# A change to a kernel

A Trainium2 kernel in raw Bass for eight cores. Each change is traced through the code before it is run; then its result is given, and at the end why.

## The inputs

From the reference program:

~~~python
kernel_name = 'mk_macaron_d2_jaxref_r8_d034b1'
~~~

The reference program's inputs, by name, type and shape, before any split over the cores:

~~~text
L0_attn_x: float32 [8, 256, 128]
L0_attn_Wqkv: float32 [384, 128]
L0_attn_Wproj: float32 [128, 128]
L0_attn_bproj: float32 [128]
L0_ffn_norm_g: float32 [128]
L0_ffn_norm_b: float32 [128]
L0_ffn_slot_g: float32 [128]
L0_ffn_slot_b: float32 [128]
L0_ffn_scale: float32 [1]
L0_ffn_slot_embeds: float32 [16, 64, 128]
L0_ffn_Wg: float32 [16, 128, 256]
L0_ffn_bg: float32 [16, 256]
L0_ffn_Wu: float32 [16, 128, 256]
L0_ffn_bu: float32 [16, 256]
L0_ffn_Wd: float32 [16, 256, 128]
L0_ffn_bd: float32 [16, 128]
L1_attn_Wq: float32 [128, 128]
L1_attn_Wk: float32 [128, 128]
L1_attn_Wv: float32 [128, 128]
L1_attn_Wo: float32 [128, 128]
L1_attn_bo: float32 [128]
L1_attn_proj: float32 [16, 32, 8]
L1_ffn_w1_w: float32 [512, 128]
L1_ffn_w1_s: float32 [512]
L1_ffn_w2_w: float32 [512, 128]
L1_ffn_w2_s: float32 [512]
L1_ffn_h1_w: float32 [512, 512]
L1_ffn_h1_s: float32 [512]
L1_ffn_h2_w: float32 [512, 512]
L1_ffn_h2_s: float32 [512]
L1_ffn_w3_w: float32 [128, 512]
L1_ffn_w3_s: float32 [128]
~~~

## The kernel

This version passes the check below. Parts that the changes do not touch are left out, as marked.

~~~python
from contextlib import ExitStack
import concourse.bass as bass
import concourse.mybir as mybir
import numpy as np
ALU = mybir.AluOpType
ACT = mybir.ActivationFunctionType
F32 = mybir.dt.float32
F32R = mybir.dt.float32r
BF16 = mybir.dt.bfloat16
I32 = mybir.dt.int32
U16 = mybir.dt.uint16
AX_X = mybir.AxisListType.X
AX_XY = mybir.AxisListType.XY
P = 128
CORES, SEQ, D = 8, 256, 128
PER = SEQ // P
EXPERTS, SLOTS, FE = 16, 64, 256
NSLOT = EXPERTS * SLOTS
ST = NSLOT // P
# ... lines 20 to 25 left out
HEADS, HD = 16, 8
FEAT = 32
HF = HEADS * FEAT
FG = HF // P
HG = HEADS // FG
QK_BANKS = (0, 1)
X_BANK = {"la": (6, 7), "f0": (0, 1), "fa": (4, 5)}
NORM_BANK = (3, 0)
KEY_ORDER = (1, 0)
PHI_BANK = ((0, 1), (4, 5))
VA = HG * HD + HG
HID = 512
HK = HID // P
# ... lines 39 to 43 left out
ATT_EPS = 1e-6
QK_SCALE = HD ** -0.5
MIXTURE_TILES = 14592
SLOT_BANK = ((2, 6), (3, 7))
DISP_BANK = (4, 5, 6, 4)
SUM_BANK = (7, 5, 7, 5)
ROWS_BY = ("PPAA", "VVAA")
# ... lines 51 to 57 stand in the diff
MOE_TOTALS = dict(
    LN_TOTALS, zt0=1, zt1=1, affine=1, z_full=1, logits=BANKS_L, max_s=BANKS_L, exp=ST, rz=1, disp_turned=BANKS_L,
    disp_a=BANKS_L // 2, disp_b=BANKS_L // 2, slots=BANKS_L, slots_t=BANKS_L, max_part=PER, max_turned=1, negmax_n=1, shifted=BANKS_L,
    comb=BANKS_L, gate_up=ST, biased=ST, gelu=ST // 2, hmid=ST // 2, hturned=ST, hmid_t=ST, down=ST // 2, eout=ST // 2, combined=PER, zcol=PER)
# ... lines 62 to 64 left out
TOTALS = {"m1": MOE_TOTALS, "f1": FFN_TOTALS}
# ... lines 66 to 73 left out
N_EARLY = columns(EARLY, (("ident", P), ("norm_g", 1), ("norm_b", 1), ("slot_g", 1), ("slot_b", 1), ("scale", 1)))
N_LATE = columns(LATE, (("wqkv", 3 * D), ("wproj", D), ("headmask", D), ("bproj", D), ("bo", D), ("fw", 4 * D),
                        ("wqk_rows", 2 * D), ("proj_bd", HF), ("featmask", VA), ("ffn_s", 4 * HK), ("w3_s", D), ("headcols", HEADS)))
def as32(ap):
    return ap.bitcast(F32)
def build(nc, ins, out):
    with ExitStack() as ctx:
        def sb(name, shape, dtype=F32, scope=ctx):
            return scope.enter_context(nc.sbuf_tensor(name, shape, dtype))
        sems = {}
        def sem(name):
            stage, _, what = name.partition("_")
            if stage in ("m0", "m1", "f0", "f1") and what != "x":
                name = f"{stage[0]}_{what}"
            if name not in sems:
                sems[name] = ctx.enter_context(nc.semaphore(name))
            return sems[name]
# ... lines 91 to 93 left out
        def reached(name, value):
            return sem(name), value + earlier(name)
# ... lines 96 to 100 left out
                return self.sem, 1
        first = sb("first", [P, TOKENS + N_EARLY])
        x = first[:, 0:TOKENS].rearrange("p (i d) -> p i d", i=PER)
        early = first[:, TOKENS:]
# ... lines 105 to 110 stand in the diff
        z = {st: sb(f"z_{st}", [P, PER, D]) for st in STAGES}
        bn = {st: sb(f"bn_{st}", [P, PER, 6]) for st in STAGES}
        mom = {st: sb(f"mom_{st}", [P, PER, 2]) for st in STAGES}
        var = {st: sb(f"var_{st}", [P, PER]) for st in STAGES}
        rstd = {st: sb(f"rstd_{st}", [P, PER]) for st in STAGES}
        x_bias = sb("x_bias", [P, 2, PER, D])
        w3_half = sb("w3_half", [P, D])
        den_rows = sb("den_rows", [1, P + D + HEADS])
        qk_feat = sb("qk_feat", [P, 2, HF])
# ... lines 120 to 130 left out
        zt = sb("zt", [P, SEQ], F32, moe)
# ... lines 132 to 134 left out
        disp_t = sb("disp_t", [P, ST, SEQ], F32, moe)
        disp = sb("disp", [P, BANKS_L, PER, 2 * P], F32, moe)
        comb = sb("comb", [P, ST, SEQ], F32, moe)
# ... lines 138 to 140 left out
        max_part = sb("max_part", [P, SEQ], F32, moe)
# ... lines 142 to 144 left out
        hmid_t = sb("hmid_t", [P, ST, FE], F32, moe)
        eout = sb("eout", [P, ST, D + 2], F32, moe)
        zcol = sb("zcol", [P, PER], F32, moe)
# ... lines 148 to 156 stand in the diff
        la_o = sb("la_o", [P, PER, D], F32, la)
# ... lines 158 to 164 stand in the diff
        fa_phi = sb("fa_phi", [P, 4, HF], F32, fav)
        fa_phit = sb("fa_phit", [P, PER, FG, P], F32, fav)
        fa_v = sb("fa_v", [P, PER, FG, VA], F32, fav)
        fa_eps = sb("fa_eps", [P, P], F32, fav)
        fa_kv = sb("fa_kv", [P, FG, VA], F32, fav)
        fa_den = sb("fa_den", [P, PER, HEADS], F32, fav)
        fa_o = sb("fa_o", [P, PER, D], F32, fav)
        fa_ot = sb("fa_ot", [P, SEQ], F32, fav)
        fav.close()
# ... lines 174 to 180 left out
        fz_hi = sb("fz_hi", [P, SEQ], F32R, ffn)
        fz_lo = sb("fz_lo", [P, SEQ], F32R, ffn)
# ... lines 183 to 188 left out
        ps = ctx.enter_context(nc.psum_tensor("ps", [P, 8, 512], F32))
        block = ctx.enter_context(nc.Block())
        def half(i):
            return slice(i * P, i * P + P)
        def lt(name):
            return late[:, LATE[name]]
# ... lines 195 to 202 left out
        SH = ST // 2
# ... lines 204 to 206 left out
        def _(sp):
# ... lines 208 to 214 left out
            sp.dma_start(late[:], ins["late"]).then_inc(sem("ld_late"), 16)
# ... lines 216 to 221 left out
        def _(pool):
            def reciprocal_deviation(st):
                for i in range(PER):
                    pool.wait_ge(*reached(f"{st}_var", i + 1))
                    pool.tensor_tensor(rstd[st][:, i:i + 1], var[st][:, i:i + 1], half_power[:, 0:1], ALU.pow).then_inc(sem(f"{st}_rstd"), 1)
            def affine_rows(st):
# ... lines 228 to 231 left out
                pool.wait_ge(*reached(f"{st}_z", PER))
                pool.tensor_tensor(z_gained[:], z[st][:], gain, ALU.mult).then_inc(sem(f"{st}_affine"), 1)
                pool.wait_ge(*reached(f"{st}_affine", 1))
                pool.tensor_tensor(z_full[:], z_gained[:], bias, ALU.add).then_inc(sem(f"{st}_z_full"), 1)
            def with_bias(st, k, name):
                pool.wait_ge(sem(f"{BEFORE[st]}_x"), PER)
                if k == 0:
                    pool.wait_ge(sem("ld_late"), 16)
# ... lines 240 to 242 left out
            pool.memset(den_rows[:, 0:P], 1.0).then_inc(sem("den_rows"), 1)
            pool.memset(den_rows[:, P:P + D], 0.0).then_inc(sem("den_rows"), 1)
            pool.memset(den_rows[:, P + D:], ATT_EPS).then_inc(sem("den_rows"), 1)
# ... lines 246 to 257 left out
            pool.tensor_tensor(rstd["m0"][:], var["m0"][:], half_power[:, 0:PER], ALU.pow).then_inc(sem("m0_rstd"), PER)
# ... lines 259 to 261 left out
            pool.wait_ge(sem("ld_late"), 16)
# ... lines 263 to 273 left out
            rows = fa_phi[:, 0, :].rearrange("p (h m) -> p h m", m=FEAT)
            pool.tensor_tensor(rows, rows, fa_shift[:, 0, :].unsqueeze(2).broadcast_to([P, HEADS, FEAT]), ALU.subtract).then_inc(sem("fa_subP"), 1)
            reciprocal_deviation("f1")
        @block.tensor
        def _(pe):
            def turn(dst, src):
                return pe.transpose(dst, src, ident)
# ... lines 281 to 289 left out
            def turn_tokens(st, banks):
                for i in range(PER):
                    pe.wait_ge(*reached(f"{st}_z", i + 1))
                    turn(ps[:, banks[i], 0:P], z[st][:, i, :])\
                        .then_inc(sem(f"{st}_zturned"), 1)
            def turn_slot_rows(h):
                for j in range(SH):
                    who = ROWS_BY[h][j]
                    pe.wait_ge(sem(f"slot_norm{who}{h}"), ROWS_BY[h][:j + 1].count(who))
                    mm = turn(ps[:, SLOT_BANK[h][j // 2], half(j % 2)], slot_rows[:, h * SH + j, :])
                    if j % 2:
                        mm.then_inc(sem("slot_turned"), 1)
            def moe_tensor(st):
# ... lines 303 to 317 left out
                for k in range(BANKS_L):
# ... lines 319 to 322 left out
                    if st == "m1" and k < 2:
                        pe.wait_ge(sem("qk_feat"), k + 1)
                    for h in range(2):
                        t = 2 * k + h
                        mm = pe.matmul(ps[:, k, h * SEQ:h * SEQ + SEQ], slot_t[:, half(t)], zt[:],
                                       start=h == 0, stop=False, skip_group_check=True)
                    mm.then_inc(sem(f"{st}_logits"), 1)
                def dispatch_ready(k):
                    pe.wait_ge(*reached(f"{st}_disp_b" if k < 2 else f"{st}_disp_a", k % 2 + 1))
                def turn_dispatch(k):
# ... lines 333 to 335 left out
                    for i in range(PER):
                        for h in range(2):
                            mm = turn(ps[:, DISP_BANK[k], i * SEQ + h * P:i * SEQ + h * P + P], disp_t[:, 2 * k + h, half(i)])
                    mm.then_inc(sem(f"{st}_disp_turned"), 1)
                def slots(k):
# ... lines 341 to 345 left out
                    for i in range(PER):
                        mm = pe.matmul(ps[:, SUM_BANK[k], 0:2 * P], z_full[:, i, :], disp[:, k, i, :], start=i == 0, stop=i == PER - 1)
                    mm.then_inc(sem(f"{st}_slots"), 1)
# ... lines 349 to 356 left out
                for i in range(PER):
                    mm = turn(ps[:, 6, half(i)], max_part[:, half(i)])
                mm.then_inc(sem(f"{st}_max_turned"), 1)
                slots(3)
                def shift():
# ... lines 362 to 364 left out
                    for k in range(BANKS_L):
                        for i in range(PER):
                            mm = pe.matmul(ps[:, k, :].rearrange("p (h i n) -> p i h n", h=2, i=PER)[:, i],
# ... lines 368 to 370 left out
                        mm.then_inc(sem(f"{st}_shifted"), 1)
                def gate_and_up(t):
# ... lines 373 to 378 left out
                    for e in range(2):
                        mm = pe.matmul(ps[e * SLOTS:e * SLOTS + SLOTS, 4 + t % HALF_T, :], slots_t[:, t * P + e * SLOTS:t * P + e * SLOTS + SLOTS],
                                       w_up[:, t, e * 2 * FE:e * 2 * FE + 2 * FE], start=True, stop=True)
                    mm.then_inc(sem(f"{st}_gate_up"), 1)
                def turn_hidden(t):
# ... lines 384 to 388 left out
                    for f in range(2):
                        mm = turn(ps[:, t % HALF_T, half(f)], hmid[:, t, half(f)])
                    mm.then_inc(sem(f"{st}_hturned"), 1)
                def down(t):
# ... lines 393 to 402 left out
                    for f in range(2):
                        for e in range(2):
                            rows = slice(e * SLOTS, e * SLOTS + SLOTS)
                            at = e * 2 * D + f * D
                            mm = pe.matmul(ps[rows, bank, half(t % 2)], hmid_t[:, t, f * P + e * SLOTS:f * P + e * SLOTS + SLOTS],
                                           w_down[:, t, at:at + D], start=f == 0, stop=f == 1, skip_group_check=True)
                    if t % 2:
                        mm.then_inc(sem(f"{st}_down"), 1)
                def combine(t, i):
                    pe.wait_ge(*reached(f"{st}_eout", t // 2 + 1))
                    mm = pe.matmul(ps[:, 6 + i, 0:D + 1], comb[:, t, half(i)], eout[:, t, 0:D + 1], start=t == 0, stop=t == ST - 1)
                    if t == ST - 1:
                        mm.then_inc(sem(f"{st}_combined"), 1)
# ... lines 416 to 420 left out
                    turn_hidden(t)
                for t in range(HALF_T):
                    down(t)
# ... lines 424 to 430 stand in the diff
                for t in range(HALF_T, ST):
                    down(t)
                for pair in ((4, 5), (6, 7)):
                    for i in range(PER):
                        for t in pair:
                            combine(t, i)
# ... lines 437 to 461 stand in the diff
                mm.then_inc(sem(f"{st}_kv_sums"), 1)
                features_of(0)
                pe.wait_ge(sem(f"{st}_qfeat"), 1)
                pe.wait_ge(sem(f"{st}_kv"), 2)
                for i in range(PER):
                    pe.matmul(ps[:, 4 + i, 0:D + HEADS], la_feat[:, 1, half(i)], la_kv[:], start=False, stop=True, skip_group_check=True)\
                        .then_inc(sem(f"{st}_sums"), 1)
                keep_clock(1, WARM["la_sums"])
# ... lines 470 to 472 left out
                for i in range(PER):
                    pe.wait_ge(sem(f"{st}_o"), i + 1)
                    turn(ps[:, 2 + i, 0:P], la_o[:, i, :]).then_inc(sem(f"{st}_oturned"), 1)
                for i in range(PER):
                    pe.wait_ge(sem(f"{st}_ot"), i + 1)
                    pe.matmul(ps[:, X_BANK[st][i], 0:D], la_ot[:, half(i)], lt("wproj"), start=False, stop=True, skip_group_check=True)\
                        .then_inc(sem(f"{st}_projected"), 1)
                features_of(1)
                keep_clock(2, WARM[st])
            def ffn_tensor(st):
                def network(exact):
# ... lines 484 to 494 left out
                    for layer in range(2):
                        def product(k, part, o):
                            at = (W12, H1)[layer] + k * HID + o * P
                            return pe.matmul(ps[:, 4 * layer + o, 0:SEQ], w[:, at:at + P], view(part[:, layer, k, :]),
                                             start=k == 0 and part is act_hi, stop=k == HK - 1 and part is act_lo, skip_group_check=True)
                        first = ((0, "hi"), (0, "lo"), (1, "hi")) if layer == 0 else ((0, "hi"), (1, "hi"), (0, "lo"))
                        for k, name in first + ((1, "lo"), (2, "hi"), (2, "lo")):
# ... lines 502 to 506 left out
                            if st == "f0" and layer == 1 and name == "hi" and k in (1, 2):
                                pe.wait_ge(*reached(f"{st}_whole1", k))
                                residual(st, k - 1, x[:, k - 1, :])
                        pe.wait_ge(*reached(f"{st}_hi{layer}", HK))
                        pe.wait_ge(*reached(f"{st}_lo{layer}", HK))
                        for o in range(HK):
# ... lines 513 to 518 stand in the diff
                with pe.If(any_low != 0):
                    network(False)
# ... lines 521 to 527 stand in the diff
                        mm = pe.matmul(ps[:, i, 0:D], act_whole[:, 2, k, half(i)], ffw[:, H2 + k * D:H2 + k * D + D],
                                       start=k == 0 and st == "f1", stop=k == HK - 1, skip_group_check=True)
                        if k == HK - 1:
                            mm.then_inc(sem(f"{st}_last"), 1)
                if st != "f1":
                    keep_clock(2, WARM[st])
# ... lines 534 to 542 stand in the diff
                        for r in range(2):
                            at = i * P + r * 64
# ... lines 545 to 565 stand in the diff
                    pe.matmul(ps[:, 2, 0:FG * VA], fa_eps[:], va[:, i, :], start=i == 0, stop=False, skip_group_check=True)
                for n, i in enumerate(KEY_ORDER):
                    pe.wait_ge(sem(f"{st}_exp"), n + 1)
                    for g in range(FG):
                        for r in range(2):
                            at = g * P + r * 64
                            mm = pe.matmul(ps[r * 64:r * 64 + 64, 2, g * VA:g * VA + VA], fa_phi[:, i, at:at + 64],
                                           fa_v[:, i, g, :], start=False, stop=n == PER - 1, skip_group_check=True)
                mm.then_inc(sem(f"{st}_kv_sums"), 1)
                for i in range(PER):
                    pe.wait_ge(sem(f"{st}_exp"), PER + i + 1)
                    for g in range(FG):
                        mm = turn(ps[:, PHI_BANK[i][g // 2], half(g % 2)], fa_phi[:, PER + i, half(g)])
                        if g % 2:
                            mm.then_inc(sem(f"{st}_phi_turned"), 1)
                pe.wait_ge(sem(f"{st}_kv"), 1)
                for i in range(PER):
                    for side in range(2):
                        pe.wait_ge(sem(f"{st}_phit{side}"), i + 1)
                    for g in range(FG):
                        for r in range(2):
                            mm = pe.matmul(ps[r * 64:r * 64 + 64, 6 + i, g * VA:g * VA + VA], fa_phit[:, i, g, r * 64:r * 64 + 64], fa_kv[:, g, :],
                                           start=True, stop=True)
                    mm.then_inc(sem(f"{st}_sums"), 1)
# ... lines 590 to 593 left out
                for i in range(PER):
                    pe.wait_ge(sem(f"{st}_o"), i + 1)
                    turn(ps[:, i, 0:P], fa_o[:, i, :]).then_inc(sem(f"{st}_oturned"), 1)
                for i in range(PER):
                    pe.wait_ge(sem(f"{st}_ot"), i + 1)
                    pe.matmul(ps[:, X_BANK[st][i], 0:D], fa_ot[:, half(i)], fw[:, 3 * D:4 * D], start=False, stop=True, skip_group_check=True)\
                        .then_inc(sem(f"{st}_projected"), 1)
# ... lines 601 to 604 left out
        def _(act):
# ... lines 606 to 611 left out
            def keep_rows(st, i):
                before = BEFORE[st]
                act.wait_ge(*reached(f"{st}_z", i + 1))
                act.copy(x[:, i, :], ps[:, X_BANK[before][i], 0:D]).then_inc(sem(f"{before}_x"), 1)
            def moe_scalar(st):
# ... lines 617 to 622 left out
                def dispatch(k):
                    act.wait_ge(*reached(f"{st}_disp_turned", k + 1))
                    act.copy(disp[:, k].rearrange("p i n -> p (i n)"), ps[:, DISP_BANK[k], :]).then_inc(sem(f"{st}_disp_a"), 1)
                def slots_out(k):
                    act.wait_ge(*reached(f"{st}_slots", k + 1))
                    act.copy(slots_t[:, 2 * k * P:2 * k * P + 2 * P], ps[:, SUM_BANK[k], 0:2 * P]).then_inc(sem(f"{st}_slots_t"), 1)
                def combine_weights(k):
                    act.wait_ge(*reached(f"{st}_shifted", k + 1))
                    act.activation(comb[:, 2 * k:2 * k + 2, :].rearrange("p t n -> p (t n)"), ps[:, k, :], ACT.Exp).then_inc(sem(f"{st}_comb"), 1)
                if st == "m0":
# ... lines 633 to 635 left out
                    act.copy(ident_r[:], ident).then_inc(sem("ident_r"), 1)
# ... lines 637 to 641 left out
                def slots_turned_out(h):
                    act.wait_ge(sem("slot_turned"), 2 * h + 1)
                    act.activation(slot_t[:, h * 512:h * 512 + 2 * P], ps[:, SLOT_BANK[h][0], 0:2 * P], ACT.Identity,
                                   bias=slot_col[:, 1:2], scale=slot_col[:, 0:1]).then_inc(sem("slot_tA"), 1)
                def tokens_out(i):
                    act.wait_ge(*reached(f"{st}_zturned", i + 1))
                    act.activation(zt[:, half(i)], ps[:, 4 + i, 0:P], ACT.Identity, bias=early_col("norm_b"), scale=early_col("norm_g"))\
                        .then_inc(sem(f"{st}_zt{i}"), 1)
# ... lines 650 to 677 left out
                def hidden_out(t):
                    act.wait_ge(*reached(f"{st}_hturned", t + 1))
                    act.copy(hmid_t[:, t, :], ps[:, t % HALF_T, 0:FE]).then_inc(sem(f"{st}_hmid_t"), 1)
                gelu(0)
                gelu(2)
                if st == "m1":
# ... lines 684 to 689 left out
                if st == "m1":
# ... lines 691 to 693 left out
                if st == "m1":
                    for u in range(2, CHECKS):
                        low_halves(u)
                if st == "m1":
                    act.preload_act_table(ACT.Silu)
# ... lines 699 to 714 stand in the diff
                features_of(0)
                for i in range(PER):
                    act.wait_ge(sem(f"{st}_oturned"), i + 1)
# ... lines 718 to 723 stand in the diff
                    act.wait_ge(*reached(f"{st}_zturned", i + 1))
                    act.copy(fz_hi[:, half(i)], ps[:, 6 + i, 0:P]).then_inc(sem(f"{st}_zhi"), 1)
                scales = lt("ffn_s")
                def silu(o):
                    act.wait_ge(*reached(f"{st}_gate", o + 1))
                    act.activation(silu_out[:, o, :], ps[:, o, 0:SEQ], ACT.Silu, scale=scales[:, o:o + 1]).then_inc(sem(f"{st}_silu"), 1)
                def rounded(o):
                    act.wait_ge(*reached(f"{st}_mixed", o + 1))
                    act.copy(act_hi[:, 0, o, :], act_whole[:, 0, o, :]).then_inc(sem(f"{st}_hi0"), 1)
# ... lines 733 to 738 left out
                act.preload_act_table(ACT.Gelu)
                for layer in range(2):
                    for o in range(HK):
                        act.wait_ge(*reached(f"{st}_hidden{layer}", o + 1))
                        scale = scales[:, (2 + layer) * HK + o:(2 + layer) * HK + o + 1]
                        if layer == 0:
# ... lines 745 to 763 stand in the diff
                        act.wait_ge(*((sem(f"{st}_subP"), 1) if a == 0 else (sem(f"{st}_sub"), a)))
                        act.activation(fa_phi[:, a, :], fa_phi[:, a, :], ACT.Exp, scale=rstd[st][:, a % PER:a % PER + 1]).then_inc(sem(f"{st}_exp"), 1)
                for i in range(PER):
                    act.wait_ge(sem(f"{st}_rstd"), i + 1)
                act.wait_ge(sem(f"{st}_vrows"), 1)
                for i in range(PER):
                    act.mul(fa_v[:, i, :, 0:HG * HD], ps[:, 1, half(i)].rearrange("p (g d) -> p g d", g=FG), rstd[st][:, i:i + 1])\
                        .then_inc(sem(f"{st}_v"), 1)
                exponentials(KEY_ORDER)
                exponentials(range(PER, 2 * PER))
                for i in range(PER):
                    act.wait_ge(sem(f"{st}_phi_turned"), 2 * i + 1)
                    act.activation(fa_phit[:, i, 0:FG // 2].rearrange("p g n -> p (g n)"), ps[:, PHI_BANK[i][0], 0:2 * P], ACT.Identity, bias=fa_eps[:, 0:1])\
                        .then_inc(sem(f"{st}_phit0"), 1)
                act.preload_act_table(ACT.Silu)
                for i in range(PER):
                    act.wait_ge(sem(f"{st}_oturned"), i + 1)
                    act.copy(fa_ot[:, half(i)], ps[:, i, 0:P]).then_inc(sem(f"{st}_ot"), 1)
            for st in STAGES:
                {"m": moe_scalar, "l": linear_attention_scalar, "f": ffn_scalar}[st[0]](st) if st != "fa" else favor_scalar(st)
            act.wait_ge(sem("f1_x"), PER)
# ... lines 785 to 798 stand in the diff
                for i in range(PER):
                    dve.wait_ge(*(rows_ready(st, i)))
                    dve.bn_stats(bn[st][:, i, :], rows_of_x(st, i)).then_inc(*go.step())
# ... lines 802 to 812 stand in the diff
            def first_moments():
                go = Steps("m0_moments")
                dve.wait_ge(sem("ld_first"), 16)
                for i in range(PER):
                    dve.bn_stats(bn["m0"][:, i, :], x[:, i, :]).then_inc(*go.step())
                for i in range(PER):
                    dve.wait_ge(go.sem, i + 1)
                    dve.bn_aggr(mom["m0"][:, i, :], bn["m0"][:, i, :]).then_inc(*go.step())
                dve.wait_ge(go.sem, go.n)
                dve.tensor_scalar(var["m0"][:], mom["m0"][:, :, 1], 1.0 + LN_EPS, LN_EPS * LN_EPS, ALU.mult, ALU.add).then_inc(sem("m0_var"), PER)
# ... lines 823 to 826 left out
            def slot_moments(h):
# ... lines 828 to 832 left out
                dve.tensor_scalar(slot_r[:, 0, cut], slot_stat[:, cut, 1], LN_EPS, None, ALU.add).then_inc(sem("slot_var"), 1)
            def slots_turned_out(h):
                dve.wait_ge(sem("slot_turned"), 2 * h + 2)
                dve.wait_ge(sem("slot_col"), 2)
                dve.tensor_scalar(slot_t[:, h * 512 + 2 * P:h * 512 + 512], ps[:, SLOT_BANK[h][1], 0:2 * P], slot_col[:, 0:1], slot_col[:, 1:2],
                                  ALU.mult, ALU.add).then_inc(sem("slot_tV"), 1)
            def token_out(st, i):
                dve.wait_ge(*reached(f"{st}_zturned", i + 1))
                dve.tensor_scalar(zt[:, half(i)], ps[:, 4 + i, 0:P], early_col("norm_g"), early_col("norm_b"), ALU.mult, ALU.add)\
                    .then_inc(sem(f"{st}_zt{i}"), 1)
# ... lines 843 to 856 left out
            def slot_columns():
                dve.wait_ge(sem("ld_first"), 16)
                for k, name in enumerate(("slot_g", "slot_b")):
                    dve.tensor_tensor(slot_col[:, k:k + 1], early_col(name), early_col("scale"), ALU.mult).then_inc(sem("slot_col"), 1)
            def moe_vector(st):
                if st == "m0":
# ... lines 863 to 869 left out
                    scaled(st)
# ... lines 871 to 873 left out
                    slot_shift(1)
                    slot_norms(1)
                    logit_maximum(st, 0)
# ... lines 877 to 883 stand in the diff
                    token_out(st, 1)
                    for k in range(BANKS_L):
                        logit_maximum(st, k)
# ... lines 887 to 890 left out
                for i in range(PER):
                    dve.tensor_reduce(max_part[:, half(i)], ps[:, 0:BANKS_L, :].rearrange("p k (h i n) -> p i n k h", h=2, i=PER)[:, i],
# ... lines 893 to 895 left out
                dve.tensor_reduce(negmax_n[:], ps[:, 6, 0:SEQ].rearrange("p (i s) -> p i s", i=PER), AX_X, ALU.max, negate=True)\
# ... lines 897 to 903 left out
                def mix(t):
                    dve.wait_ge(*reached(f"{st}_gelu", t // 2 + 1))
                    at = t % HALF_T
                    dve.tensor_tensor(hmid[:, t:t + 2, :], gate_up_of(t, 2, slice(FE, 2 * FE)), gate[:, at:at + 2, :], ALU.mult).then_inc(sem(f"{st}_hmid"), 1)
                def experts_out(t):
                    dve.wait_ge(*reached(f"{st}_down", t // 2 + 1))
                    dve.tensor_tensor(eout[:, t:t + 2, 0:D], ps[:, 4 + t // 2 % 2, 0:2 * D].rearrange("p (t d) -> p t d", t=2),
                                      w_down[:, t:t + 2, DOWN_BIAS:], ALU.add).then_inc(sem(f"{st}_eout"), 1)
# ... lines 912 to 921 left out
                if st == "m1":
# ... lines 923 to 926 left out
                if st == "m1":
# ... lines 928 to 931 left out
                if st == "m1":
                    dve.wait_ge(sem("la_x"), PER)
                for i in range(PER):
                    dve.wait_ge(*reached(f"{st}_combined", i + 1))
                    dve.reciprocal(zcol[:, i:i + 1], ps[:, 6 + i, D:D + 1]).then_inc(sem(f"{st}_zcol"), 1)
# ... lines 937 to 961 stand in the diff
                for i in range(PER):
                    dve.wait_ge(sem(f"{st}_divide"), i + 1)
                    dve.tensor_tensor(la_o[:, i, :].rearrange("p (h d) -> p h d", d=HD), ps[:, 4 + i, 0:D].rearrange("p (h d) -> p h d", d=HD),
                                      la_den[:, i, :].unsqueeze(2).broadcast_to([P, HEADS, HD]), ALU.mult).then_inc(sem(f"{st}_o"), 1)
            def ffn_vector(st):
                def low(layer, o, ready):
                    dve.wait_ge(*reached(f"{st}_hi{layer}", o + 1))
                    dve.wait_ge(*reached(f"{st}_{ready}", o + 1))
                    dve.tensor_tensor(act_lo[:, layer, o, :], act_whole[:, layer, o, :], as32(act_hi[:, layer, o, :]), ALU.subtract)\
                        .then_inc(sem(f"{st}_lo{layer}"), 1)
                normalise(st)
                scaled(st)
                for i in range(PER):
                    dve.wait_ge(*reached(f"{st}_zhi", i + 1))
                    dve.tensor_tensor(fz_lo[:, half(i)], ps[:, 6 + i, 0:P], as32(fz_hi[:, half(i)]), ALU.subtract).then_inc(sem(f"{st}_zlo"), 1)
                scales = lt("ffn_s")
                for o in range(HK):
                    dve.wait_ge(*reached(f"{st}_up", o + 1))
                    dve.wait_ge(*reached(f"{st}_silu", o + 1))
                    dve.scalar_tensor_tensor(act_whole[:, 0, o, :], ps[:, 4 + o, 0:SEQ], scales[:, HK + o:HK + o + 1], silu_out[:, o, :],
                                             ALU.mult, ALU.mult).then_inc(sem(f"{st}_mixed"), 1)
                    if o >= 1:
                        low(0, o - 1, "mixed")
# ... lines 985 to 992 stand in the diff
                    low(1, o, "whole1")
                if st == "f1":
                    dve.wait_ge(sem("fa_x"), PER)
                for i in range(PER if st == "f1" else 0):
                    dve.wait_ge(*reached(f"{st}_last", i + 1))
                    dve.tensor_tensor(x[:, i, :], ps[:, i, 0:D], x[:, i, :], ALU.add).then_inc(sem(f"{st}_x"), 1)
            def favor_vector(st):
                def by_head(ap):
                    return ap.rearrange("p (h m) -> p h m", m=FEAT)
                def maximum(a):
                    dve.wait_ge(sem(f"{st}_xw"), a + 1)
                    dve.tensor_reduce(fa_max[:, a, :], by_head(ps[:, 4 + a, :]), AX_X, ALU.max).then_inc(sem(f"{st}_max"), 1)
                def shift(a):
# ... lines 1006 to 1008 left out
                    dve.wait_ge(sem(f"{st}_rstd"), i + 1)
                    dve.scalar_tensor_tensor(fa_shift[:, a, :], ps[:, NORM_BANK[a // PER], i * HEADS:i * HEADS + HEADS], rstd[st][:, i:i + 1],
                                             fa_max[:, a, :], ALU.mult, ALU.add).then_inc(sem(f"{st}_shift"), 1)
                def subtract(a):
                    dve.wait_ge(sem(f"{st}_shift"), a + 1)
# ... lines 1014 to 1021 stand in the diff
                shift(1)
                subtract(1)
                for step in (maximum, shift, subtract):
# ... lines 1025 to 1027 left out
                dve.tensor_tensor(fa_kv[:], ps[:, 2, 0:FG * VA].rearrange("p (g v) -> p g v", g=FG), lt("featmask").unsqueeze(1).broadcast_to([P, FG, VA]),
                                  ALU.mult).then_inc(sem(f"{st}_kv"), 1)
# ... lines 1030 to 1032 left out
                for i in range(PER):
                    dve.wait_ge(sem(f"{st}_phi_turned"), 2 * i + 2)
                    dve.tensor_scalar(fa_phit[:, i, FG // 2:].rearrange("p g n -> p (g n)"), ps[:, PHI_BANK[i][1], 0:2 * P], ATT_EPS, None, ALU.add)\
                        .then_inc(sem(f"{st}_phit1"), 1)
                for i in range(PER):
                    dve.wait_ge(sem(f"{st}_sums"), i + 1)
                    dve.tensor_scalar(den[i], sums[i][:, :, HG * HD:], ATT_EPS * FEAT, None, ALU.add).then_inc(*go.step())
# ... lines 1040 to 1042 left out
                    dve.tensor_tensor(fa_o[:, i, :].rearrange("p (g h d) -> p g h d", g=FG, h=HG),
                                      sums[i][:, :, 0:HG * HD].rearrange("p g (h d) -> p g h d", h=HG),
                                      den[i].unsqueeze(3).broadcast_to([P, FG, HG, HD]), ALU.mult).then_inc(sem(f"{st}_o"), 1)
            for st in STAGES:
                {"m": moe_vector, "l": linear_attention_vector, "f": ffn_vector}[st[0]](st) if st != "fa" else favor_vector(st)
def arrange(a):
# ... lines 1049 to 1052 left out
    rows = lambda m, k: np.ascontiguousarray(m.reshape(k, P, -1).transpose(1, 0, 2).reshape(P, -1))
# ... lines 1054 to 1084 left out
def kernel(**inputs):
# ... lines 1086 to 1091 left out
    tokens = a["L0_attn_x"].reshape(CORES, PER, P, D).transpose(0, 2, 1, 3).reshape(CORES, P, TOKENS)
# ... lines 1093 to 1098 left out
~~~

## The check

Each version is built for the chip and then run in the instruction-level simulator with its race detector on. The run must end, and the outputs must be finite and agree with the reference within bounds. A version can fail by a data race, a semaphore race, a deadlock, NaN or inf, wrong values, a read of memory that it has not written, or a refusal by the build. The simulator fills memory that was never written with NaN and refuses most reads of bytes that still belong to an earlier tile. The race detector takes semaphore waits and drains, with what follows from them, as order. Queue order serves between TensorE's matmuls and transposes, except in the row-tile case below; on another engine it does not order a compute instruction's write after an earlier compute instruction's read, whatever the distance. It also counts as data races, when nothing orders them, two engines on one PSUM bank and 32-partition quadrant, reads included; two matmuls from different row tiles of one tiling mode into one bank and quadrant; and two Pool instructions in which different Q7 cores both read or both write the same 16 partitions, the cores being counted from each operand's start partition. A wait on an engine's compute instruction covers its earlier compute instructions. Most reads of SBUF or PSUM bytes last written under another tensor's name are refused, padding included.

## Change 1, to the kernel above

~~~diff
--- before.py
+++ after.py
@@ -51,7 +51,7 @@
 TOKENS = PER * D
 CHECKS = 4
 HALF_T = ST // 2
-WARM = {"start": 4, "tokens": 4, "rows": 2, "slots": 2, "m0": 3, "la_sums": 2, "la": 4, "m1": 3, "f0": 4, "fa_sums": 2, "fa": 9}
+WARM = {"start": 4, "tokens": 4, "rows": 2, "slots": 2, "m0": 0, "la_sums": 2, "la": 4, "m1": 2, "f0": 1, "fa_sums": 2, "fa": 9}
 STAGES = ("m0", "la", "m1", "f0", "fa", "f1")
 BEFORE = dict(zip(STAGES, ("ld",) + STAGES[:-1]))
 LN_TOTALS = dict(moments=2 * PER, var=PER, rstd=PER, z=PER, zturned=PER)
@@ -105,6 +105,7 @@
         late = sb("late", [P, N_LATE])
         ident = early[:, EARLY["ident"]]
         ident_r = sb("ident_r", [P, P], F32R)
+        centre = sb("centre", [P, P])
         norm_rows = sb("norm_rows", [P, 2 * D])
         half_power = sb("half_power", [P, ST // 2])
         zeros = sb("zeros", [P, 512])
@@ -148,9 +149,10 @@
         moe.close()
         la = ExitStack()
         la_zt = sb("la_zt", [P, SEQ], F32, la)
+        la_xt = sb("la_xt", [P, SEQ], F32, la)
         la_v = sb("la_v", [P, PER, D + 2], F32, la)
         la_exp = sb("la_exp", [P, 2, SEQ], F32, la)
-        la_min = sb("la_min", [P, 2, SEQ], F32, la)
+        la_relu = sb("la_relu", [P, 2, SEQ], F32, la)
         la_feat = sb("la_feat", [P, 2, SEQ], F32, la)
         la_kv = sb("la_kv", [P, D + HEADS], F32, la)
         la_den = sb("la_den", [P, PER, HEADS], F32, la)
@@ -158,7 +160,7 @@
         la_ot = sb("la_ot", [P, SEQ], F32, la)
         la.close()
         fav = ExitStack()
-        fa_zt = sb("fa_zt", [P, SEQ], F32, fav)
+        fa_xt = sb("fa_xt", [P, SEQ], F32, fav)
         fa_sq = sb("fa_sq", [P, 2, SEQ], F32, fav)
         fa_max = sb("fa_max", [P, 4, HEADS], F32, fav)
         fa_shift = sb("fa_shift", [P, 4, HEADS], F32, fav)
@@ -424,7 +426,7 @@
                 for t in range(HALF_T, ST):
                     turn_hidden(t)
                 if st == "m0":
-                    pe.wait_ge(sem("twos"), 1)
+                    pe.wait_ge(sem("filled"), 1)
                 for t in range(HALF_T):
                     for i in range(PER):
                         combine(t, i)
@@ -437,25 +439,38 @@
                     if st == "m1" and pair[0] == 4:
                         pe.wait_ge(sem("inexact_max"), 1)
                         turn(ps[0:1, 4, 0:P], inexact_max[:, 0:1]).then_inc(sem("inexact_turned"), 1)
+                if st == "m0":
+                    pe.wait_ge(sem("ld_late"), 16)
+                    pe.wait_ge(sem("filled"), 2)
+                    pe.matmul(ps[:, 1, 0:2 * D], centre[:], lt("wqkv")[:, D:3 * D], start=True, stop=True).then_inc(sem("centred"), 1)
+                else:
+                    pe.matmul(ps[:, 3, 0:3 * D], centre[:], lt("fw")[:, 0:3 * D], start=True, stop=True).then_inc(sem("centred"), 1)
                 keep_clock_long(2, WARM[st])
             def linear_attention_tensor(st):
                 def features_of(k):
                     pe.matmul(ps[:, QK_BANKS[k], :], lt("wqk_rows")[:, k * D:k * D + D], lt("proj_bd"), start=True, stop=True).then_inc(sem("qk_feat_ps"), 1)
-                turn_tokens(st, (0, 7))
-                pe.wait_ge(sem("ld_late"), 16)
-                wqkv = lt("wqkv")
-                for i in range(PER):
-                    pe.wait_ge(sem(f"{st}_zt"), i + 1)
-                    pe.matmul(ps[:, 2 + i, 0:D], la_zt[:, half(i)], wqkv[:, D:2 * D], start=True, stop=True).then_inc(sem(f"{st}_keys"), 1)
-                pe.matmul(ps[:, 1, 0:SEQ], wqkv[:, 0:D], la_zt[:], start=True, stop=True).then_inc(sem(f"{st}_queries"), 1)
-                for i in range(PER):
-                    mm = pe.matmul(ps[:, 7, half(i)], la_zt[:, half(i)], wqkv[:, 2 * D:3 * D], start=True, stop=True)
+                wqkv, fw = lt("wqkv"), lt("fw")
+                for i in range(PER):
+                    pe.wait_ge(sem("m0_x"), i + 1)
+                    turn(ps[:, 4 + i, 0:P], x[:, i, :]).then_inc(sem(f"{st}_xturned"), 1)
+                for k in range(2):
+                    mm = pe.matmul(ps[:, 6, half(k)], fw[:, k * D:k * D + D], centre[:], start=True, stop=True)
+                mm.then_inc(sem("centred"), 1)
+                for i in range(PER):
+                    pe.wait_ge(sem(f"{st}_xt"), i + 1)
+                    pe.matmul(ps[:, 2 + i, 0:D], la_xt[:, half(i)], wqkv[:, D:2 * D], start=True, stop=True).then_inc(sem(f"{st}_keys"), 1)
+                pe.wait_ge(sem("weights"), 2)
+                for i in range(PER):
+                    mm = pe.matmul(ps[:, 6, half(i)], la_xt[:, half(i)], wqkv[:, 2 * D:3 * D], start=True, stop=True)
                 mm.then_inc(sem(f"{st}_values"), 1)
                 pe.wait_ge(sem("den_rows"), 3)
                 for i in range(PER):
                     pe.matmul(ps[:, 4 + i, 0:D + HEADS], den_rows[:, 0:P], den_rows[:, P:], start=True, stop=False, skip_group_check=True)
-                pe.wait_ge(sem(f"{st}_v"), 1)
-                pe.wait_ge(sem("la_ones"), 1)
+                turn_tokens(st, (0, 7))
+                pe.wait_ge(sem(f"{st}_zt"), PER)
+                pe.matmul(ps[:, 1, 0:SEQ], wqkv[:, 0:D], la_zt[:], start=True, stop=True).then_inc(sem(f"{st}_queries"), 1)
+                pe.wait_ge(sem("filled"), 3)
+                pe.wait_ge(sem(f"{st}_v"), PER)
                 for i in range(PER):
                     pe.wait_ge(sem(f"{st}_kfeat"), i + 1)
                     mm = pe.matmul(ps[:, 6, 0:D + 1], la_feat[:, 0, half(i)], la_v[:, i, 0:D + 1], start=i == 0, stop=i == PER - 1)
@@ -513,6 +528,7 @@
                             product(HK - 1, act_hi, o)
                             product(HK - 1, act_lo, o).then_inc(sem(f"{st}_hidden{layer}"), 1)
                 if st == "f0":
+                    pe.wait_ge(sem("weights"), 3)
                     pe.wait_ge(sem("inexact"), 1)
                     pe.wait_ge(sem("ffw_hi"), 16)
                 any_low = pe.value_load(inexact[:], min_val=0, max_val=1)
@@ -521,7 +537,7 @@
                 with pe.If(any_low == 0):
                     network(True)
                 if st == "f0":
-                    pe.wait_ge(sem("w3_scaled"), 1)
+                    pe.wait_ge(sem("w3_scaled"), 2)
                 for k in range(HK):
                     pe.wait_ge(*reached(f"{st}_whole2", k + 1))
                     for i in range(PER):
@@ -534,9 +550,9 @@
             def favor_tensor(st):
                 fw = lt("fw")
                 def transposed(k):
-                    pe.matmul(ps[:, 0, 0:SEQ], fw[:, k * D:k * D + D], fa_zt[:], start=True, stop=True).then_inc(sem(f"{st}_qk"), 1)
+                    pe.matmul(ps[:, 0, 0:SEQ], fw[:, k * D:k * D + D], fa_xt[:], start=True, stop=True).then_inc(sem(f"{st}_qk"), 1)
                 def features(a):
-                    pe.matmul(ps[:, 4 + a, :], fa_zt[:, half(a % 2)], qk_feat[:, a // 2, :], start=True, stop=True).then_inc(sem(f"{st}_xw"), 1)
+                    pe.matmul(ps[:, 4 + a, :], fa_xt[:, half(a % 2)], qk_feat[:, a // 2, :], start=True, stop=True).then_inc(sem(f"{st}_xw"), 1)
                 def norms(k):
                     pe.wait_ge(sem(f"{st}_sq"), k + 1)
                     for i in range(PER):
@@ -545,21 +561,23 @@
                             mm = pe.matmul(ps[r * 64:r * 64 + 64, NORM_BANK[k], i * HEADS:i * HEADS + HEADS], fa_sq[:, k, at:at + 64],
                                            lt("headcols"), start=True, stop=True)
                     mm.then_inc(sem(f"{st}_norms"), 1)
-                turn_tokens(st, (6, 7))
-                pe.wait_ge(sem(f"{st}_zt"), 1)
+                for i in range(PER):
+                    pe.wait_ge(sem("f0_x"), i + 1)
+                    turn(ps[:, 6 + i, 0:P], x[:, i, :]).then_inc(sem(f"{st}_xturned"), 1)
+                pe.wait_ge(sem(f"{st}_xt"), 1)
                 features(0)
-                pe.wait_ge(sem(f"{st}_zt"), PER)
+                pe.wait_ge(sem(f"{st}_xt"), PER)
                 transposed(0)
                 features(1)
                 norms(0)
                 features(2)
                 transposed(1)
                 for i in range(PER):
-                    mm = pe.matmul(ps[:, 1, half(i)], fa_zt[:, half(i)], fw[:, 2 * D:3 * D], start=True, stop=True)
+                    mm = pe.matmul(ps[:, 1, half(i)], fa_xt[:, half(i)], fw[:, 2 * D:3 * D], start=True, stop=True)
                 mm.then_inc(sem(f"{st}_vrows"), 1)
                 features(3)
                 norms(1)
-                pe.wait_ge(sem("fa_const"), 2)
+                pe.wait_ge(sem("filled"), 5)
                 pe.wait_ge(sem(f"{st}_v"), PER)
                 va = fa_v[:].rearrange("p i g v -> p i (g v)")
                 for i in range(PER):
@@ -699,16 +717,32 @@
                 else:
                     act.preload_act_table(ACT.Exp)
             def linear_attention_scalar(st):
-                for i in range(PER):
+                def key_exponentials(i):
+                    act.wait_ge(sem(f"{st}_keys"), i + 1)
+                    act.wait_ge(sem(f"{st}_rstd"), i + 1)
+                    act.activation(la_exp[:, 0, half(i)], ps[:, 2 + i, 0:D], ACT.Exp, scale=rstd[st][:, i:i + 1]).then_inc(sem(f"{st}_kexp"), 1)
+                def values(i):
+                    act.wait_ge(sem(f"{st}_values"), 1)
+                    act.mul(la_v[:, i, 0:D], ps[:, 6, half(i)], rstd[st][:, i:i + 1]).then_inc(sem(f"{st}_v"), 1)
+                def turned_out(i):
                     act.wait_ge(sem(f"{st}_zturned"), i + 1)
                     act.copy(la_zt[:, half(i)], ps[:, 7 * i, 0:P]).then_inc(sem(f"{st}_zt"), 1)
-                for i in range(PER):
-                    act.wait_ge(sem(f"{st}_keys"), i + 1)
-                    act.activation(la_exp[:, 0, half(i)], ps[:, 2 + i, 0:D], ACT.Exp).then_inc(sem(f"{st}_kexp"), 1)
+                act.wait_ge(sem("centred"), 1)
+                act.copy(lt("wqkv")[:, D:3 * D], ps[:, 1, 0:2 * D]).then_inc(sem("weights"), 1)
+                for i in range(PER):
+                    act.wait_ge(sem(f"{st}_xturned"), i + 1)
+                    act.copy(la_xt[:, half(i)], ps[:, 4 + i, 0:P]).then_inc(sem(f"{st}_xt"), 1)
+                act.wait_ge(sem("centred"), 2)
+                act.copy(lt("wqk_rows"), ps[:, 6, 0:2 * D]).then_inc(sem("weights"), 1)
+                key_exponentials(0)
+                values(0)
+                turned_out(0)
+                key_exponentials(1)
+                turned_out(1)
+                values(1)
                 act.wait_ge(sem(f"{st}_queries"), 1)
                 act.activation(la_exp[:, 1, :], ps[:, 1, 0:SEQ], ACT.Exp).then_inc(sem(f"{st}_qexp"), 1)
-                act.wait_ge(sem(f"{st}_values"), 1)
-                act.copy(la_v[:, :, 0:D], ps[:, 7, 0:SEQ].rearrange("p (i c) -> p i c", i=PER)).then_inc(sem(f"{st}_v"), 1)
+                act.activation(la_relu[:, 1, :], ps[:, 1, 0:SEQ], ACT.Relu).then_inc(sem(f"{st}_qrelu"), 1)
                 def features_of(k):
                     act.wait_ge(sem("qk_feat_ps"), k + 1)
                     act.mul(qk_feat[:, k, :], ps[:, QK_BANKS[k], :], QK_SCALE).then_inc(sem("qk_feat"), 1)
@@ -718,6 +752,9 @@
                     act.copy(la_ot[:, half(i)], ps[:, 2 + i, 0:P]).then_inc(sem(f"{st}_ot"), 1)
                 features_of(1)
             def ffn_scalar(st):
+                if st == "f0":
+                    act.wait_ge(sem("centred"), 3)
+                    act.copy(lt("fw")[:, 0:3 * D], ps[:, 3, 0:3 * D]).then_inc(sem("weights"), 1)
                 for i in range(PER):
                     if st == "f1":
                         keep_rows(st, i)
@@ -745,19 +782,20 @@
                             act.activation(act_hi[:, 1, o, :], ps[:, o, 0:SEQ], ACT.Gelu, scale=scale).then_inc(sem(f"{st}_hi1"), 1)
                         act.activation(act_whole[:, layer + 1, o, :], ps[:, 4 * layer + o, 0:SEQ], ACT.Gelu, scale=scale)\
                             .then_inc(sem(f"{st}_whole{layer + 1}"), 1)
-                if st == "f0":
-                    act.preload_act_table(ACT.Exp)
             def favor_scalar(st):
                 for i in range(PER):
-                    keep_rows(st, i)
-                    act.wait_ge(sem(f"{st}_zturned"), i + 1)
-                    act.copy(fa_zt[:, half(i)], ps[:, 6 + i, 0:P]).then_inc(sem(f"{st}_zt"), 1)
+                    act.wait_ge(*reached("f0_last", i + 1))
+                    act.copy(x[:, i, :], ps[:, X_BANK["f0"][i], 0:D]).then_inc(sem("f0_x"), 1)
+                for i in range(PER):
+                    act.wait_ge(sem(f"{st}_xturned"), i + 1)
+                    act.copy(fa_xt[:, half(i)], ps[:, 6 + i, 0:P]).then_inc(sem(f"{st}_xt"), 1)
                 def squares(k):
                     act.wait_ge(sem(f"{st}_qk"), k + 1)
                     act.activation(fa_sq[:, k, :], ps[:, 0, 0:SEQ], ACT.Square, scale=QK_SCALE * 0.5 ** 0.5).then_inc(sem(f"{st}_sq"), 1)
                 squares(0)
                 act.wait_ge(sem(f"{st}_max"), 1)
                 act.copy(fa_phi[:, 0, :], ps[:, 4, :]).then_inc(sem(f"{st}_copied"), 1)
+                act.preload_act_table(ACT.Exp)
                 squares(1)
                 def exponentials(tiles):
                     for a in tiles:
@@ -785,14 +823,14 @@
             act.dma_start(out.rearrange("(t p) d -> p t d", p=P)[:, 1, :], x[:, 1, :]).then_inc(sem("stored"), 16)
         @block.vector
         def _(dve):
+            def in_psum(before):
+                return before in ("la", "fa")
             def rows_ready(st, i):
                 before = BEFORE[st]
-                if before not in X_BANK:
-                    return sem(f"{before}_x"), i + 1
-                return reached(f"{before}_last", i + 1) if before == "f0" else (sem(f"{before}_projected"), i + 1)
+                return sem(f"{before}_projected" if in_psum(before) else f"{before}_x"), i + 1
             def rows_of_x(st, i):
                 before = BEFORE[st]
-                return ps[:, X_BANK[before][i], 0:D] if before in X_BANK else x[:, i, :]
+                return ps[:, X_BANK[before][i], 0:D] if in_psum(before) else x[:, i, :]
             def normalise(st):
                 go = Steps(f"{st}_moments")
                 a, b = (1.0 + LN_EPS, LN_EPS * LN_EPS) if st[0] == "m" else (1.0, LN_EPS)
@@ -802,11 +840,9 @@
                     dve.wait_ge(go.sem, go.n)
                     dve.bn_aggr(mom[st][:, i, :], bn[st][:, i, :]).then_inc(*go.step())
                     dve.wait_ge(go.sem, go.n)
-                    if st == "fa":
-                        dve.tensor_scalar(z[st][:, i, :], rows_of_x(st, i), mom[st][:, i, 0:1], None, ALU.subtract).then_inc(sem(f"{st}_z"), 1)
                     dve.tensor_scalar(var[st][:, i:i + 1], mom[st][:, i, 1:2], a, b, ALU.mult, ALU.add).then_inc(sem(f"{st}_var"), 1)
-            def scaled(st):
-                for i in range(PER):
+            def scaled(st, *tiles):
+                for i in tiles or range(PER):
                     dve.wait_ge(*reached(f"{st}_rstd", i + 1))
                     dve.tensor_scalar(z[st][:, i, :], rows_of_x(st, i), mom[st][:, i, 0:1], rstd[st][:, i:i + 1], ALU.subtract, ALU.mult)\
                         .then_inc(sem(f"{st}_z"), 1)
@@ -877,7 +913,8 @@
                     slots_turned_out(1)
                     for k in range(1, BANKS_L):
                         logit_maximum(st, k)
-                    dve.memset(eout[:, :, D:D + 2], 2.0).then_inc(sem("twos"), 1)
+                    dve.memset(eout[:, :, D:D + 2], 2.0).then_inc(sem("filled"), 1)
+                    dve.tensor_scalar(centre[:], ident, 1.0 / D, None, ALU.subtract).then_inc(sem("filled"), 1)
                 else:
                     normalise(st)
                     scaled(st)
@@ -937,25 +974,29 @@
                     dve.wait_ge(*reached(f"{st}_zcol", i + 1))
                     dve.scalar_tensor_tensor(x[:, i, :], ps[:, 6 + i, 0:D], zcol[:, i:i + 1], x[:, i, :], ALU.mult, ALU.add).then_inc(sem(f"{st}_x"), 1)
             def linear_attention_vector(st):
+                def positive_keys(i):
+                    dve.wait_ge(sem(f"{st}_kexp"), i + 1)
+                    dve.tensor_scalar(la_relu[:, 0, half(i)], ps[:, 2 + i, 0:D], rstd[st][:, i:i + 1], 0.0, ALU.mult, ALU.max)\
+                        .then_inc(sem(f"{st}_krelu"), 1)
                 def key_features(i):
-                    dve.wait_ge(sem(f"{st}_kexp"), i + 1)
-                    dve.tensor_scalar(la_min[:, 0, half(i)], la_exp[:, 0, half(i)], 1.0, None, ALU.min).then_inc(sem(f"{st}_kmin"), 1)
-                    dve.wait_ge(sem(f"{st}_kmin"), i + 1)
-                    dve.scalar_tensor_tensor(la_feat[:, 0, half(i)], ps[:, 2 + i, 0:D], 0.0, la_min[:, 0, half(i)], ALU.max, ALU.add)\
+                    dve.wait_ge(sem(f"{st}_krelu"), i + 1)
+                    dve.scalar_tensor_tensor(la_feat[:, 0, half(i)], la_exp[:, 0, half(i)], 1.0, la_relu[:, 0, half(i)], ALU.min, ALU.add)\
                         .then_inc(sem(f"{st}_kfeat"), 1)
                 normalise(st)
-                scaled(st)
-                dve.memset(la_v[:, :, D:D + 2], 1.0).then_inc(sem("la_ones"), 1)
-                for i in range(PER):
-                    key_features(i)
-                dve.wait_ge(sem(f"{st}_qexp"), 1)
-                dve.tensor_scalar(la_min[:, 1, :], la_exp[:, 1, :], 1.0, None, ALU.min).then_inc(sem(f"{st}_qmin"), 1)
-                dve.wait_ge(sem(f"{st}_qmin"), 1)
-                dve.scalar_tensor_tensor(la_feat[:, 1, :], ps[:, 1, 0:SEQ], 0.0, la_min[:, 1, :], ALU.max, ALU.add).then_inc(sem(f"{st}_qfeat"), 1)
+                scaled(st, 0)
+                positive_keys(0)
+                scaled(st, 1)
+                dve.memset(la_v[:, :, D:D + 2], 1.0).then_inc(sem("filled"), 1)
+                key_features(0)
+                positive_keys(1)
+                key_features(1)
                 dve.wait_ge(sem("ld_late"), 16)
                 dve.wait_ge(sem(f"{st}_kv_sums"), 1)
                 dve.tensor_scalar(la_kv[:, D:D + HEADS], lt("headcols"), ps[:, 6, D:D + 1], None, ALU.mult).then_inc(sem(f"{st}_kv"), 1)
                 dve.tensor_tensor(la_kv[:, 0:D], ps[:, 6, 0:D], lt("headmask"), ALU.mult).then_inc(sem(f"{st}_kv"), 1)
+                dve.wait_ge(sem(f"{st}_qexp"), 1)
+                dve.wait_ge(sem(f"{st}_qrelu"), 1)
+                dve.scalar_tensor_tensor(la_feat[:, 1, :], la_exp[:, 1, :], 1.0, la_relu[:, 1, :], ALU.min, ALU.add).then_inc(sem(f"{st}_qfeat"), 1)
                 for i in range(PER):
                     dve.wait_ge(sem(f"{st}_sums"), i + 1)
                     dve.reciprocal(la_den[:, i, :], ps[:, 4 + i, D:D + HEADS]).then_inc(sem(f"{st}_divide"), 1)
@@ -985,8 +1026,8 @@
                 low(0, HK - 1, "mixed")
                 if st == "f0":
                     w3 = ffw[:, H2:].rearrange("p (k d) -> p k d", k=HK)
-                    dve.tensor_scalar(w3_half[:], lt("w3_s"), 0.5, None, ALU.mult).then_inc(sem("w3_half"), 1)
-                    dve.wait_ge(sem("w3_half"), 1)
+                    dve.tensor_scalar(w3_half[:], lt("w3_s"), 0.5, None, ALU.mult).then_inc(sem("w3_scaled"), 1)
+                    dve.wait_ge(sem("w3_scaled"), 1)
                     dve.wait_ge(sem("ld_ffw"), 16)
                     dve.tensor_tensor(w3, w3, w3_half[:].unsqueeze(1).broadcast_to([P, HK, D]), ALU.mult).then_inc(sem("w3_scaled"), 1)
                 for o in range(HK):
@@ -1014,8 +1055,8 @@
                     dve.tensor_tensor(by_head(fa_phi[:, a, :]), by_head(ps[:, 4 + a, :]),
                                       fa_shift[:, a, :].unsqueeze(2).broadcast_to([P, HEADS, FEAT]), ALU.subtract).then_inc(sem(f"{st}_sub"), 1)
                 normalise(st)
-                dve.memset(fa_v[:, :, :, HG * HD:], 1.0).then_inc(sem("fa_const"), 1)
-                dve.memset(fa_eps[:], ATT_EPS).then_inc(sem("fa_const"), 1)
+                dve.memset(fa_v[:, :, :, HG * HD:], 1.0).then_inc(sem("filled"), 1)
+                dve.memset(fa_eps[:], ATT_EPS).then_inc(sem("filled"), 1)
                 maximum(0)
                 maximum(1)
                 shift(0)
~~~

### Trace

1. Hunks in order.
 - WARM: m0 3→0, m1 3→2, f0 4→1.
 - SBUF: adds `centre` (512 B per partition) and `la_xt` (1 KiB); renames la_min→`la_relu` and fa_zt→`fa_xt`.
 - PE m0/m1: `twos`→`filled`; new matmul into bank 1 (m0, 256 columns) or bank 3 (m1, 384 columns), with `centred`.
 - PE la: turns x into banks 4/5; bank 6 gets centred fw rows; keys use banks 2/3, values bank 6; z is turned into 0/7 later.
 - PE f0: waits `weights` 3 and `w3_scaled` 2.
 - PE fa: x is turned into 6/7; `filled` 5.
 - ACT la, f0, fa: weight copies, rstd scales, Relu, x copied out; Exp preload moved.
 - DVE: rows_ready, scaled, centre, la features, memsets, w3 scaling.

2. Is the algebra kept? `centre` is `ident - 1/D`, symmetric. `centre.T @ W` gives CW, so x·CW is (x−mean)·W. Keys then take `scale=rstd` in Exp, and `positive_keys` computes max(rstd·k, 0). Values take `act.mul(..., rstd)`. The feature was max(k,0)+min(exp k,1); it is now min(exp,1)+relu, the same sum. Queries still use normalised z with the untouched `wqkv[:, 0:D]`. In fa, z was only x−mean, with rstd applied downstream; centred weights replace that subtraction. For `wqk_rows`, `fw_k.T @ centre` is (C·W_k)ᵀ, the orientation `features_of` consumes if the host packs W_kᵀ there; the packing is left out, but the old pairing of `transposed(k)` with `qk_feat` requires it.

3. Shared semaphores: can different increments meet one wait? `filled` has five increments, all DVE: eout (1), centre (2), la_v (3), fa_v (4), fa_eps (5). PE waits 1, 2, 3, 5. `centred` is PE only (m0, la, m1); ACT waits 1, 2, 3. `weights` is ACT only; PE waits 2 and 3. `w3_scaled` is DVE only, 1 then 2. VectorE and ScalarE are strict FIFO and matmuls complete in program order in the Trainium skill's TensorE page, so each value names one instruction.

4. Semaphore total, against the 256 on the core, of which some are reserved. Nine new: filled, centred, weights, la_xturned, la_xt, la_krelu, la_qrelu, fa_xturned, fa_xt. Nine gone: twos, la_ones, fa_const, la_kmin, la_qmin, w3_half, fa_zturned, fa_zt, fa_z. The net change is zero. `f0_x` existed through keep_rows.

5. m0 end: who last used bank 1? Hidden turns `t % HALF_T`, read by ACT `hidden_out`. `down(t)` consumes every hmid_t before this point; its exact waits are left out. `ld_late` 16 and `filled` 2 protect the operands. ACT waits `centred` 1 before overwriting wqkv columns D:3D, which orders the PE read before the write. `keep_clock_long(2, 0)` has its body left out.

6. la PE, tile 0 then 1. `wait m0_x i+1`, turn into bank 4+i; DVE's experts_out reads of 4/5 precede m0_x. Bank 6 is written after m0_x reaches 2, so both combine reads are finished. ACT copies xt0, xt1, then waits `centred` 2 and copies bank 6 into wqk_rows. Keys wait `xt`, which covers the earlier `weights` 1 copy. Values overwrite bank 6 after `weights` 2. kv_sums overwrites it again after `la_v` PER, so after both ACT reads. den_rows into 4/5 follows both xt waits. z turns use bank 0 and bank 7, the latter free since m0_x 2.

7. Deadlock across ACT, DVE and PE? ACT key_exp(0) needs keys 1 and rstd 1; values(0) needs values 1, which PE issues before its z turns. turned_out(0) needs z 1, from DVE `scaled(st, 0)`. DVE positive_keys(0) needs kexp 1, already given. scaled(1) follows, then key_exp(1), turned_out(1), values(1). DVE positive_keys(1) waits kexp 2, reachable after turned_out(0). PE waits zt 2, issues queries, then waits v 2. DVE does kv before qfeat; kv_sums needs `filled` 3, kfeat and v, not qfeat. The chain advances. `tiles or range(PER)` takes `(0,)` as truthy.

8. Bank conflicts in la. Bank 2: ACT Exp finishes (kexp) before DVE positive_keys; bank 3 likewise. Bank 1: ACT alone reads queries; PE's `keep_clock(1, ...)` follows qfeat, which waits qexp and qrelu. features_of(0) in bank 0 follows `zt` PER. DVE's kv read of bank 6 comes after kv_sums. All separated.

9. SBUF overlay: la_xt moves later la buffers up 1 KiB. Does la now reach `eout`, whose twos are filled only in m0 and read in m1? la sums to about 12 KiB. Before eout lie disp_t 8 KiB, disp 8, comb 8 and hmid_t 8, so the column of twos survives. la_v is filled before kv_sums: columns 0:D by ACT, D:D+2 by DVE (`filled` 3). The earlier readers of the overlaid bytes precede m0_x or xturned.

10. m1/f0: bank 3 takes 3D = 384 columns, under 512. ACT waits `centred` 3 and copies to fw 0:3D; column block 3D:4D, the projection, is left alone. PE f0 waits `weights` 3 before network, whose layer 0 writes bank 3. The la reads of fw precede `centred` 3 on PE.

11. fa: rows_ready("fa") is now `f0_x`. ACT waits f0_last i+1, copies bank i into x, increments; residual's reads of x came earlier on PE. PE turns x into 6/7 after f0_x, with layer-1 Gelu reads covered by whole2. `features(2)` into bank 6 and `transposed(0)` into bank 0 both follow xt PER, which covers ACT's x copies. DVE's memsets follow both f0_x waits, hence the last products. No printed line still waits fa_z.

12. Operands: DVE positive_keys has one PSUM tensor, a [P,1] pointer and an immediate; the new scalar_tensor_tensor forms have two SBUF inputs starting at partition 0. Exp and Relu share a table set. The Exp preload now sits before the fa exponentials and after Square, a function not changed here. w3_half is read after `w3_scaled` 1, and PE waits 2.

13. No fault follows from the printed lines. The riskiest access is the bank 6 reuse in la, closed by `weights` 2 and by `la_v` PER. What remains uncertain is the omitted keep_clock body with count 0 and the omitted Pool waits. The forecast is a pass.

Verdict before the run: it passes the check (chance of passing: 82 in 100).

### Result

The version passed the check. It also gave the right result on a Trainium2 chip.

## Why change 1 passed

A near version failed with a data race:

~~~text
PsumBankConflict: PSUM bank conflict (core 0): Activation READ(ps) and the earlier DVE READ(ps) both use PSUM bank 2, partitions 0-31, and nothing orders them: the earlier instruction is DVE instruction #75 and engine Activation is only synchronized with DVE instructions through #70.
[cut]
~~~

From that version to this one (the hunks that bear on the fault; 2 others are left out):

~~~diff
--- before.py
+++ after.py
@@ -459,5 +459,9 @@
                 for i in range(PER):
                     pe.wait_ge(sem(f"{st}_xt"), i + 1)
-                    pe.matmul(ps[:, 2 + i, 0:2 * D], la_xt[:, half(i)], wqkv[:, D:3 * D], start=True, stop=True).then_inc(sem(f"{st}_keys"), 1)
+                    pe.matmul(ps[:, 2 + i, 0:D], la_xt[:, half(i)], wqkv[:, D:2 * D], start=True, stop=True).then_inc(sem(f"{st}_keys"), 1)
+                pe.wait_ge(sem("weights"), 2)
+                for i in range(PER):
+                    mm = pe.matmul(ps[:, 6, half(i)], la_xt[:, half(i)], wqkv[:, 2 * D:3 * D], start=True, stop=True)
+                mm.then_inc(sem(f"{st}_values"), 1)
                 pe.wait_ge(sem("den_rows"), 3)
                 for i in range(PER):
@@ -467,6 +471,6 @@
                 pe.matmul(ps[:, 1, 0:SEQ], wqkv[:, 0:D], la_zt[:], start=True, stop=True).then_inc(sem(f"{st}_queries"), 1)
                 pe.wait_ge(sem("filled"), 3)
-                for i in range(PER):
-                    pe.wait_ge(sem(f"{st}_v"), i + 1)
+                pe.wait_ge(sem(f"{st}_v"), PER)
+                for i in range(PER):
                     pe.wait_ge(sem(f"{st}_kfeat"), i + 1)
                     mm = pe.matmul(ps[:, 6, 0:D + 1], la_feat[:, 0, half(i)], la_v[:, i, 0:D + 1], start=i == 0, stop=i == PER - 1)
@@ -720,5 +723,6 @@
                     act.activation(la_exp[:, 0, half(i)], ps[:, 2 + i, 0:D], ACT.Exp, scale=rstd[st][:, i:i + 1]).then_inc(sem(f"{st}_kexp"), 1)
                 def values(i):
-                    act.mul(la_v[:, i, 0:D], ps[:, 2 + i, D:2 * D], rstd[st][:, i:i + 1]).then_inc(sem(f"{st}_v"), 1)
+                    act.wait_ge(sem(f"{st}_values"), 1)
+                    act.mul(la_v[:, i, 0:D], ps[:, 6, half(i)], rstd[st][:, i:i + 1]).then_inc(sem(f"{st}_v"), 1)
                 def turned_out(i):
                     act.wait_ge(sem(f"{st}_zturned"), i + 1)
@@ -972,9 +976,8 @@
             def linear_attention_vector(st):
                 def positive_keys(i):
-                    dve.wait_ge(sem(f"{st}_keys"), i + 1)
+                    dve.wait_ge(sem(f"{st}_kexp"), i + 1)
                     dve.tensor_scalar(la_relu[:, 0, half(i)], ps[:, 2 + i, 0:D], rstd[st][:, i:i + 1], 0.0, ALU.mult, ALU.max)\
                         .then_inc(sem(f"{st}_krelu"), 1)
                 def key_features(i):
-                    dve.wait_ge(sem(f"{st}_kexp"), i + 1)
                     dve.wait_ge(sem(f"{st}_krelu"), i + 1)
                     dve.scalar_tensor_tensor(la_feat[:, 0, half(i)], la_exp[:, 0, half(i)], 1.0, la_relu[:, 0, half(i)], ALU.min, ALU.add)\
~~~

The likeliest place to break was PSUM bank 2 (and 3), which ScalarE and VectorE both read for the keys. `key_exponentials` reads `ps[:, 2 + i, 0:D]` on ScalarE, and `positive_keys` reads the same bytes on VectorE. The deciding rule is in the Trainium skill's PSUM page and in the check: two engines on one bank and quadrant collide, reads against reads included.

Two edits keep them apart. `dve.wait_ge(sem(f"{st}_kexp"), i + 1)` puts the ScalarE Exp of tile i before VectorE's read. `values` now reads `ps[:, 6, half(i)]`, so no ScalarE read of the keys' product is left to follow VectorE's; the later `la_ot` copy from the same bank waits for `la_oturned`, which comes after VectorE's `la_o`.

In the near version `positive_keys` waited only on `la_keys`, and `values` read `ps[:, 2 + i, D:2 * D]`. Its message names a ScalarE read of bank 2 after DVE #75, with ScalarE synchronised only through #70. #75 is likely `positive_keys(0)`; the ScalarE read is the Exp or the `mul` of tile 0, and the message does not say which. With the `kexp` wait alone, the `mul` would still lack order against VectorE (not run).

Bank 6 is then safe through `weights` 2 before the values matmul and `la_v` at `PER` before the key-value sums.

The trace in hindsight. Step 8 decided it: "ACT Exp finishes (kexp) before DVE positive_keys", together with step 1's "values bank 6". Step 13 ranked the bank 6 reuse riskiest; the near run shows that bank 2 was the sharper place, which step 8 had already closed.

Step 12 is false in "The Exp preload now sits before the fa exponentials and after Square": it stands between `squares(0)` and `squares(1)`, so one Square follows it. The counts hold: nine semaphores each way, and the la buffers total 11,984 bytes.

Step 2 inferred the host packing of `wqk_rows`, and steps 5 and 13 rested on left-out waits and the `keep_clock` bodies; the pass settles these for the checked runs.

To carry over. When a change lets ScalarE and VectorE both read a matmul result in PSUM, list every read of that bank and quadrant by either engine and find the semaphore that orders each pair, even where both only read and the columns are disjoint.
